# A change to a kernel

A Trainium2 kernel in raw Bass. Each change is traced through the code before it is run; then its result is given, and at the end why.

## The inputs

From the reference program:

~~~python
kernel_name = 'mk_flamingo_gated_d1_seqx_r4_4faa87'
~~~

The reference program's inputs, by name, type and shape:

~~~text
x: float32 [8, 512, 256]
ctx_1024: float32 [8, 512, 256]
g_xattn: float32 [1]
g_ffn: float32 [1]
L0_xattn_wq: float32 [256, 256]
L0_xattn_bq: float32 [256]
L0_xattn_wk: float32 [256, 256]
L0_xattn_bk: float32 [256]
L0_xattn_wv: float32 [256, 256]
L0_xattn_bv: float32 [256]
L0_xattn_wo: float32 [256, 256]
L0_xattn_bo: float32 [256]
L0_xattn_pos_bias: float32 [512, 512]
L0_xattn_gamma: float32 [256]
L0_xattn_beta: float32 [256]
L0_xattn_w1: float32 [256, 1024]
L0_xattn_b1: float32 [1024]
L0_xattn_w2: float32 [1024, 256]
L0_xattn_b2: float32 [256]
L0_ffn_W_r: float32 [256, 256]
L0_ffn_W_k: float32 [256, 256]
L0_ffn_W_v: float32 [256, 256]
L0_ffn_mu_r: float32 [256]
L0_ffn_mu_k: float32 [256]
~~~

## The kernel

This version passes the check below. Parts that the changes do not touch are left out, as marked.

~~~python
from contextlib import ExitStack
import concourse.bass as bass
from concourse import mybir
F32 = mybir.dt.float32
F32R = mybir.dt.float32r
ALU = mybir.AluOpType
ACT = mybir.ActivationFunctionType
AX_X = mybir.AxisListType.X
P = 128
BATCH = 8
T = 512
D = 256
H = 1024
BAND = 64
EPS = 1e-5
TT = T // P
DC = D // P
HC = H // P
NQ = HC // 2
PAIR = 1024
HD = 6
WIN = 2 * P
FAR = 64 + TT
# ... lines 24 to 29 stand in the diff
NVEC = C_GF + 1
def window(j):
    return min(max(j * P - BAND, 0), T - WIN)
def flamingo_gated_block(nc, A_x, A_ctx, A_vec, A_rows, A_far, A_pos, A_wk, A_wq, A_wv, A_wo,
                         A_w1, A_w2, A_fk, A_fr, A_fv, out):
    ctx = ExitStack()
    with ctx:
        def sb(name, cols, dt=F32):
# ... lines 38 to 40 left out
        ident = sb("ident", P)
        vec = sb("vec", NVEC)
        neg_bq = sb("neg_bq", DC)
        gates = sb("gates", 3)
        b1 = sb("b1", HC)
        neg_b1 = sb("neg_b1", HC)
        gamma_t = sb("gamma_t", D)
        beta_t = sb("beta_t", D)
        bo_rows = sb("bo_rows", D)
        gamma_rows = sb("gamma_rows", D)
        bias_rows = sb("bias_rows", D)
        bv_rows = sb("bv_rows", D)
        minus_half, minus_one, eps_col = sb("minus_half", TT), sb("minus_one", TT), sb("eps_col", TT)
        unit_cols = [PAIR] * (NU - 1) + [DC * D]
# ... lines 55 to 58 left out
        tile_rows = sb("tile_rows", TT * FAR, F32R)
        far_c = sb("far_c", T, F32R)
        c_col = sb("c_col", TT)
        sums_r = [sb(f"sums_r{part}", D, F32R) for part in range(2)]
# ... lines 63 to 65 left out
        emb = [sb(f"emb{p}", TT * D) for p in range(2)]
        norm = sb("norm", TT * D)
        emb_hi, emb_lo = sb("emb_hi", DC * T, F32R), sb("emb_lo", DC * T, F32R)
# ... lines 69 to 71 left out
        ek_hi, ek_lo = sb("ek_hi", TT * D, F32R), sb("ek_lo", TT * D, F32R)
        y_hi, y_lo = ek_hi, ek_lo
        ev_hi, ev_lo = sb("ev_hi", TT * D, F32R), sb("ev_lo", TT * D, F32R)
        sq_hi, sq_lo = ev_hi, ev_lo
        res = sb("res", TT * D)
        val = res
        a_rows = [sb(f"a_rows{p}", TT * D) for p in range(2)]
# ... lines 79 to 82 left out
        x_beta = sb("x_beta", TT * D)
        x1 = sb("x1", TT * D)
        xn_t = sb("xn_t", DC * (T + 1))
        x_in = sb("x_in", TT * D)
# ... lines 87 to 89 left out
        far_in = xr[:, 0:2 * TT * FAR]
        xr_hi, xr_lo = hid_hi[0], hid_lo[0]
        out_sb = sb("out_sb", TT * D)
        stage = [hid[0], hid[1], x1, out_sb]
        UNIT_STAGE = [0, 1, 0, 1, 2, 3, 2, 3]
        KINDS = ("head", "mid", "ff", "fin")
# ... lines 96 to 104 left out
        def bank(pair, b=0, n=512):
            o = pair * PAIR + 512 * b
            return ps[:, o:o + n]
# ... lines 108 to 111 left out
        vec_landed, rows_landed, far_landed = sem("vec_landed"), sem("rows_landed"), sem("far_landed")
        tile_rows_done, c_col_done, far_masked, far_turned = (sem("tile_rows_done"), sem("c_col_done"),
                                                              sem("far_masked"), sem("far_turned"))
# ... lines 115 to 121 left out
        w_lo_done = [sem(f"w_lo_done{u}") for u in range(NU)]
# ... lines 123 to 130 left out
        norm_done = {k: sem(f"norm_{k}_done") for k in ("head", "mid", "fin")}
        emb_bo_done, ff_sum_done = sem("emb_bo_done"), sem("ff_sum_done")
        a_scaled_done, a_rows_done = sem("a_scaled_done"), sem("a_rows_done")
        emb_done, emb_turned, emb_hi_done, emb_lo_done = (sem("emb_done"), sem("emb_turned"), sem("emb_hi_done"),
                                                          sem("emb_lo_done"))
        k_done, kmax_done, kbias_done = sem("k_done"), sem("kmax_done"), sem("kbias_done")
        ek_done, v_done, q_done, val_done, exp_q_done = (sem("ek_done"), sem("v_done"), sem("q_done"), sem("val_done"),
                                                         sem("exp_q_done"))
        ek_turned, ek_hi_done, ek_lo_done = sem("ek_turned"), sem("ek_hi_done"), sem("ek_lo_done")
        ev_done, ev_hi_done, ev_lo_done = sem("ev_done"), sem("ev_hi_done"), sem("ev_lo_done")
        den_done, num_done, den_read, recip_done = sem("den_done"), sem("num_done"), sem("den_read"), sem("recip_done")
# ... lines 142 to 146 left out
        beta_w1_done, b1_done = sem("beta_w1_done"), sem("b1_done")
# ... lines 148 to 168 left out
        def tile(ap, a, n=D):
            return ap[:, a * n:(a + 1) * n]
        def low(eng, dst, src, hi, ready, count, done):
            eng.wait_ge(ready, count)
            eng.tensor_tensor(dst, src, f32(hi), ALU.subtract).then_inc(done, 1)
# ... lines 174 to 177 left out
        def y_low(eng, n):
            low(eng, y_lo, y, y_hi, y_hi_done, n + 1, y_lo_done)
        def sq_low(eng, n):
            low(eng, sq_lo, xk, sq_hi, sq_hi_done, n + 1, sq_lo_done)
        def make_emb(eng, n, p):
            eng.wait_ge(ctx_landed, 16 * (n + 1))
            eng.wait_ge(norm_done["head"], TT * (n + 1))
            eng.tensor_tensor(emb[p], x_in, emb[p], ALU.add).then_inc(emb_done, 1)
# ... lines 186 to 212 left out
        HP = [0, 2, 0, 1]
# ... lines 214 to 216 left out
        W1_UNITS = (2, 3)
# ... lines 218 to 233 left out
        def _(sp):
            def batch_dma(sb_tile, dram, n):
                return sb_tile.rearrange("p (b a d) -> p b a d", b=1, a=TT), rows_of(dram, n)
            def load_x(n):
                after(sp, emb_done, n)
                sp.dma_start(*batch_dma(x_in, A_x, n)).then_inc(x_landed, 16)
# ... lines 240 to 252 left out
            sp.dma_start(vec, A_vec).then_inc(vec_landed, 16)
            load_x(1)
            load_ctx(1, 1)
            sp.dma_start(far_in, A_far).then_inc(far_landed, 16)
            for k, row in ((4, bv_rows), (2, bo_rows), (0, gamma_t), (0, gamma_rows), (1, beta_t), (3, bias_rows)):
                sp.dma_start(row, A_rows[:, k * D:(k + 1) * D]).then_inc(rows_landed, 16)
            for u in (2, 3):
                sp.wait_ge(w_lo_done[u - 2], 1)
# ... lines 261 to 266 left out
            for u in (6, 7):
                sp.wait_ge(w_lo_done[u - 2], 1)
# ... lines 269 to 286 left out
        def _(pool):
            def stats(kind, n):
# ... lines 289 to 292 left out
                pool.tensor_tensor(nm[kind], mvs[:, 0], minus_one, ALU.mult).then_inc(ve_done[kind], 1)
# ... lines 294 to 300 left out
                pool.tensor_tensor(nmr[kind], nm[kind], rs[kind], ALU.mult).then_inc(nmr_done[kind], 1)
            def with_row(dst, src, row, op, done):
                r = row.rearrange("p (o d) -> p o d", o=1).to_broadcast([P, TT, D])
# ... lines 304 to 307 left out
            def scale_a(n, p):
# ... lines 309 to 311 left out
                with_row(a_rows[p], norm, gamma_rows, ALU.mult, a_scaled_done)
# ... lines 313 to 315 left out
            def unit_low(u):
                pool.wait_ge(w_hi_done, u + 1)
                pool.tensor_tensor(w_lo[u], stage[UNIT_STAGE[u]], f32(w_hi[u]), ALU.subtract).then_inc(w_lo_done[u], 1)
            def emb_plus_bo(n, p):
                pool.wait_ge(emb_turned, n + 1)
                pool.wait_ge(rows_landed, 16 * 6)
                add_row(emb[p], bo_rows, emb_bo_done)
# ... lines 323 to 326 left out
            def ev_low(n):
                low(pool, ev_lo, val, ev_hi, ev_hi_done, n + 1, ev_lo_done)
            pool.memset(ident, 0.0).then_inc(ident_set, 1)
            pool.wait_ge(ident_set, 1)
            pool.affine_select(out=ident, in_=ident, compare_op=ALU.not_equal, fill=1.0, base=0,
# ... lines 332 to 336 left out
            stats("head", 0)
            for u in range(2):
                v = stage[2 + u].rearrange("p (a j) -> p a j", a=2)
                pool.wait_ge(pos_landed[u], 16)
                pool.affine_select(out=v, in_=v, compare_op=ALU.is_gt, fill=0.0, base=BAND + 2 * u * P,
                                   pattern=[[P, 2], [-1, T]], channel_multiplier=1).then_inc(pos_masked, 1)
                pool.wait_ge(pos_masked, 2 * u + 1)
# ... lines 344 to 360 stand in the diff
                ev_low(i)
                if has(a):
                    delta_of(pool, a)
                    xk_low(pool, a)
                    xr_low(pool, a)
                if has(d):
                    emb_plus_bo(d, 1 - p)
                y_low(pool, i)
                if has(e):
                    stats("head", e)
# ... lines 371 to 389 left out
            pool.tensor_tensor(xk, xk, xk, ALU.mult).then_inc(sq_done, 1)
            stats("fin", b)
        @block.vector
        def _(dve):
            def row_stats(kind, n, src, between=None):
# ... lines 395 to 397 left out
                if between is not None:
# ... lines 399 to 406 left out
            def head_stats(n):
                dve.wait_ge(x_landed, 16 * (n + 1))
                row_stats("head", n, x_in)
            def emb_low(n):
                dve.wait_ge(emb_hi_done, n + 1)
                dve.tensor_tensor(emb_lo, pair(0), f32(emb_hi), ALU.subtract).then_inc(emb_lo_done, 1)
            def key_max(n, src=1):
                dve.wait_ge(k_done, n + 1)
                after(dve, kbias_done, DC * n)
                dve.tensor_reduce(neg_kmax, pair(src).rearrange("p (c t) -> p c t", c=DC), AX_X, ALU.max, negate=True
                                  ).then_inc(kmax_done, 1)
                dve.wait_ge(kmax_done, n + 1)
                after(dve, ek_done, DC * n)
                for c in range(DC):
                    bk = vec[:, C_BK + c:C_BK + c + 1]
                    dve.tensor_scalar(kbias[:, c:c + 1], neg_kmax[:, c:c + 1], bk, bk, ALU.subtract, ALU.add
                                      ).then_inc(kbias_done, 1)
            def pos_max(u):
                dve.wait_ge(pos_masked, 2 * u + 2)
                dve.tensor_reduce(pos_nmax[:, 2 * u:2 * u + 2], stage[2 + u].rearrange("p (a j) -> p a j", a=2), AX_X,
                                  ALU.max, negate=True).then_inc(pos_max_done, 1)
            def keep_values(n, src=1):
                dve.wait_ge(v_done, n + 1)
                after(dve, scaled_done, TT * (n - 1))
                after(dve, norm_done["mid"], TT * n)
                if n == 0:
                    dve.wait_ge(rows_landed, 16 * 6)
                bv = bv_rows.rearrange("p (o d) -> p o d", o=1).to_broadcast([P, TT, D])
                dve.tensor_tensor(val.rearrange("p (a d) -> p a d", a=TT), pair(src).rearrange("p (a d) -> p a d", a=TT),
                                  bv, ALU.add).then_inc(val_done, 1)
            def sum_keys(n):
                after(dve, ek_rows_done, n)
                for c in range(DC):
                    dve.wait_ge(ek_done, DC * n + c + 1)
                    dve.tensor_reduce(tile(ek_sums, c, TT), tile(ek_t, c, T).rearrange("p (j t) -> p j t", j=TT), AX_X,
                                      ALU.add).then_inc(ek_summed, 1)
                dve.wait_ge(ek_summed, DC * (n + 1))
                after(dve, sums_done, 2 * n)
                dve.tensor_copy(ek_rows.rearrange("p (c k r) -> p c k r", c=DC, k=3)[:, :, :, 0:TT],
                                ek_sums.rearrange("p (c k j) -> p c k j", c=DC, k=1).to_broadcast([P, DC, 3, TT])
                                ).then_inc(ek_rows_done, 1)
# ... lines 448 to 450 left out
            def weigh_values(n):
                dve.wait_ge(val_done, n + 1)
                dve.tensor_tensor(val, pair(0), val, ALU.mult).then_inc(ev_done, 1)
            def unit_low(u):
                dve.wait_ge(w_hi_done, u + 1)
                n = unit_cols[u]
                raw, hi, lo = stage[UNIT_STAGE[u]][:, :n], f32(w_hi[u])[:, :n], w_lo[u][:, :n]
                if u in W1_UNITS:
                    k = u - W1_UNITS[0]
                    dve.scalar_tensor_tensor(out=lo, in0=raw, scalar=vec[:, C_GAMMA + k:C_GAMMA + k + 1], in1=hi,
                                             op0=ALU.mult, op1=ALU.subtract).then_inc(w_lo_done[u], 1)
                else:
                    dve.tensor_tensor(lo, raw, hi, ALU.subtract).then_inc(w_lo_done[u], 1)
            def sums_low(n, part):
                dve.wait_ge(sums_hi_done, 2 * n + part + 1)
                r = sums_r[part]
                dve.tensor_tensor(r[64:FAR], bank(2, part, D)[64:FAR], f32(r)[64:FAR], ALU.subtract).then_inc(sums_lo_done, 1)
            def recip(n, c):
                dve.wait_ge(den_done, DC * n + c + 1)
                dve.wait_ge(exp_q_done, DC * n + c + 1)
                if c == 0:
                    dve.wait_ge(ek_turned, n + 1)
                dve.scalar_tensor_tensor(out=tile(y, c, T), in0=tile(gate_q, c, T), scalar=1.0, in1=bank(1, c),
                                         op0=ALU.add, op1=ALU.mult).then_inc(den_read, 1)
                dve.wait_ge(den_read, DC * n + c + 1)
                dve.reciprocal(tile(y, c, T), tile(y, c, T)).then_inc(recip_done, 1)
            def make_y(n):
                for c in range(DC):
                    dve.wait_ge(num_done, DC * n + c + 1)
                    dve.wait_ge(recip_done, DC * n + c + 1)
                    dve.tensor_tensor(tile(y, c, T), bank(2, c), tile(y, c, T), ALU.mult).then_inc(y_done, 1)
            def scale_ff(n):
# ... lines 483 to 487 left out
                for a in range(TT):
                    dve.scalar_tensor_tensor(out=tile(x1_of(n), a), in0=tile(res, a), scalar=mv["ff"][:, 2 * a:2 * a + 1],
                                             in1=gamma_t, op0=ALU.subtract, op1=ALU.mult).then_inc(scaled_done, 1)
            def finish_x1(n):
                dve.wait_ge(rs_done["ff"], n + 1)
                dve.wait_ge(x_beta_done, n + 1)
                for a in range(TT):
                    dve.wait_ge(scaled_done, TT * n + a + 1)
                    dve.scalar_tensor_tensor(out=tile(x1_of(n), a), in0=tile(x1_of(n), a), scalar=rs["ff"][:, a:a + 1],
                                             in1=tile(x_beta, a), op0=ALU.mult, op1=ALU.add).then_inc(x1_done, 1)
# ... lines 498 to 510 left out
            def normalise_tiles(kind, src, tiles):
                dst = x_in if kind == "head" else norm
                for a in tiles:
                    dve.tensor_scalar(tile(dst, a), tile(src, a), rs[kind][:, a:a + 1], nmr[kind][:, a:a + 1],
                                      ALU.mult, ALU.add).then_inc(norm_done[kind], 1)
# ... lines 516 to 524 left out
            def mixed(n, dst, mu, done, chunks):
                for c in chunks:
                    dve.wait_ge(delta_done, DC * n + c + 1)
                    dve.scalar_tensor_tensor(out=tile(dst, c, T), in0=tile(delta_buf(n), c, T), scalar=vec[:, mu + c:mu + c + 1],
                                             in1=xn_t[:, c * (T + 1):c * (T + 1) + T], op0=ALU.mult, op1=ALU.add
# ... lines 530 to 534 left out
            def square(n):
                dve.wait_ge(relu_k_done, n + 1)
                dve.tensor_tensor(xk, xk, pair(key_pair(n)), ALU.mult).then_inc(sq_done, 1)
            def gate_ffn(n, parts=1, h=0):
# ... lines 539 to 542 left out
                dve.scalar_tensor_tensor(out=part(out_of(n)), in0=part(xr_of(n)), scalar=1.0, in1=part(pair(0)),
                                         op0=ALU.add, op1=ALU.mult).then_inc(gated_done, 1)
            def make_out(n, parts=1, h=0):
# ... lines 546 to 548 left out
                dve.scalar_tensor_tensor(out=part(out_of(n)), in0=part(out_of(n)), scalar=gates[:, 1:2],
                                         in1=part(x1_of(n)), op0=ALU.mult, op1=ALU.add).then_inc(out_done, 1)
            def attention_sum(n, p):
# ... lines 552 to 554 left out
                dve.wait_ge(ev_lo_done, n + 1)
# ... lines 556 to 558 left out
            def first_attention_sum():
                dve.wait_ge(emb_bo_done, 1)
                dve.wait_ge(ev_lo_done, 1)
                for h in range(2):
                    dve.wait_ge(*((wo_half_done, 1) if h == 0 else (wo_done, 1)))
                    dve.tensor_tensor(tile(res, h, 2 * D), bank(2, h), tile(emb[0], h, 2 * D), ALU.add
# ... lines 565 to 572 left out
            def a_low(n):
                dve.wait_ge(a_hi_done, DC * (n + 1))
                dve.tensor_tensor(a_lo, pair(2), f32(a_hi), ALU.subtract).then_inc(a_lo_done, 1)
            def make_b1():
                dve.wait_ge(beta_w1_done, 1)
                dve.tensor_tensor(b1, bank(3, 0, HC), vec[:, C_B1:C_B1 + HC], ALU.add).then_inc(b1_done, 1)
                dve.wait_ge(b1_done, 1)
                dve.tensor_scalar(neg_b1, b1, -1.0, None, ALU.mult).then_inc(neg_b1_done, 1)
            def hidden_low(n, q):
                j = NQ * n + q
                after(dve, w2_done, j - 1)
                for b in range(2):
                    m = 2 * q + b
                    dve.wait_ge(hid_shifted, 2 * j + b + 1)
                    dve.scalar_tensor_tensor(out=tile(hid_lo[q % 2], b, T), in0=bank(HP[q], b), scalar=neg_b1[:, m:m + 1],
                                             in1=tile(hid[q % 2], b, T), op0=ALU.max, op1=ALU.subtract
                                             ).then_inc(hid_lo_done, 1)
            dve.memset(ek_rows, 0.0).then_inc(const_set, 1)
            dve.memset(xn_t[:, 0:1], 0.0).then_inc(const_set, 1)
            dve.memset(xn_t[:, T + 1:T + 2], 0.0).then_inc(const_set, 1)
            head_stats(0)
            dve.wait_ge(nmr_done["head"], 1)
            normalise_tiles("head", x_in, range(TT - FIRST_DVE, TT))
            dve.wait_ge(ctx_landed, 16)
            dve.wait_ge(norm_done["head"], TT)
            for h in range(2):
                v = tile(emb[0], h, 2 * D)
# ... lines 600 to 611 stand in the diff
                dve.wait_ge(ew_hi_done, j // 2 * 2 + 2)
                dve.tensor_tensor(tile(ew_lo, j, WIN), ew_window(j), f32(tile(ew_hi, j, WIN)), ALU.subtract
                                  ).then_inc(ew_lo_done, 1)
            keys_low(0)
            dve.wait_ge(far_hi_done, 1)
            dve.tensor_tensor(far_c[32:64], bank(1, 1)[32:64], f32(far_c)[32:64], ALU.subtract).then_inc(far_lo_done, 1)
            keep_values(0, 3)
            sums_low(0, 0)
            weigh_values(0)
            recip(0, 0)
# ... lines 622 to 646 stand in the diff
            def step(i, p):
                a, b, d, e = i - 2, i - 1, i + 1, i + 2
                sums_low(i, 0)
                recip(i, 0)
                sums_low(i, 1)
                if has(a):
                    mix_k(a)
                if has(d):
                    emb_low(d)
# ... lines 656 to 661 left out
                if has(d):
                    key_max(d)
                if i == 1:
                    unit_low(6)
                    unit_low(7)
                if has(e):
                    head_stats(e)
                hidden_low(b, 2)
                if has(d):
                    sum_keys(d)
                attention_sum(i, p)
                hidden_low(b, 3)
# ... lines 674 to 679 left out
                ff_stats(b, lambda: a_low(i))
# ... lines 681 to 683 left out
                hidden_low(i, 0)
                hidden_low(i, 1)
                normalise_fin(b)
                if has(d):
                    keep_values(d)
# ... lines 689 to 692 left out
            hidden_low(b, 2)
# ... lines 694 to 696 left out
            hidden_low(b, 3)
# ... lines 698 to 720 left out
        def _(act):
            def normalise_tile(kind, src, a):
                act.activation(tile(x_in if kind == "head" else norm, a), tile(src, a), ACT.Identity, bias=nmr[kind][:, a:a + 1],
                               scale=rs[kind][:, a:a + 1]).then_inc(norm_done[kind], 1)
            def normalise(kind, n, src):
                if kind == "head":
                    after(act, emb_done, n)
                elif kind == "mid":
                    after(act, fin_turned, DC * (n - 1))
                else:
                    act.wait_ge(mid_turned, most(n + 2, BATCH))
                    act.wait_ge(a_scaled_done, most(n + 2, BATCH))
                act.wait_ge(nmr_done[kind], n + 1)
                for a in range(FIN_DVE if kind == "fin" else 0, TT - FIRST_DVE if kind == "mid" else TT):
                    normalise_tile(kind, src, a)
            def unit_high(u):
                act.wait_ge(unit_landed[u], unit_count(u))
                n = unit_cols[u]
                if u in W1_UNITS:
                    k = u - W1_UNITS[0]
                    act.activation(w_hi[u][:, :n], stage[UNIT_STAGE[u]][:, :n], ACT.Identity,
                                   scale=vec[:, C_GAMMA + k:C_GAMMA + k + 1]).then_inc(w_hi_done, 1)
                else:
                    act.activation(w_hi[u][:, :n], stage[UNIT_STAGE[u]][:, :n], ACT.Copy).then_inc(w_hi_done, 1)
            def emb_high(n):
                act.wait_ge(emb_turned, n + 1)
                act.activation(emb_hi, pair(0), ACT.Copy).then_inc(emb_hi_done, 1)
            def exp_keys(n, src=1):
                act.wait_ge(kbias_done, DC * (n + 1))
                after(act, y_lo_done, n)
                for c in range(DC):
                    act.activation(tile(ek_t, c, T), bank(src, c), ACT.Exp, bias=kbias[:, c:c + 1]).then_inc(ek_done, 1)
            def exp_q(n, src=1):
                act.wait_ge(q_done, n + 1)
                after(act, den_read, DC * n)
                for c in range(DC):
                    act.activation(tile(gate_q, c, T), bank(src, c), ACT.Exp, bias=neg_bq[:, c:c + 1], scale=-1.0
                                   ).then_inc(exp_q_done, 1)
# ... lines 759 to 762 left out
            def sums_high(n, part):
# ... lines 764 to 766 left out
                act.activation(sums_r[part][0:FAR], bank(2, part, D)[0:FAR], ACT.Copy).then_inc(sums_hi_done, 1)
            def ev_high(n):
                act.wait_ge(ev_done, n + 1)
                after(act, fv_done, n - 2)
                act.activation(ev_hi, val, ACT.Copy).then_inc(ev_hi_done, 1)
            def turned_copy(n):
                after(act, xr_done, DC * n)
                for c in range(DC):
                    o = c * (T + 1) + 1
                    act.wait_ge(fin_turned, DC * n + c + 1)
                    act.activation(xn_t[:, o:o + T], bank(2, c), ACT.Copy).then_inc(xn_t_done, 1)
# ... lines 778 to 788 left out
            def tanh_r(n):
                act.wait_ge(fr_done, n + 1)
                act.activation(xr_of(n), pair(2), ACT.Tanh, scale=0.5).then_inc(tanh_r_done, 1)
            def square_high(n):
                act.wait_ge(sq_done, n + 1)
                act.wait_ge(num_done, most(DC * (n + 3), DC * BATCH))
# ... lines 795 to 798 left out
            def a_high(n):
                after(act, w1_done, NQ * n)
                act.wait_ge(mid_turned, n + 1)
                for c in range(DC):
                    act.activation(tile(a_hi, c, T), bank(2, c), ACT.Copy).then_inc(a_hi_done, 1)
            def hidden_high(n, q):
# ... lines 805 to 809 left out
                for b in range(2):
                    m = 2 * q + b
                    act.activation(tile(hid_hi[q % 2], b, T), bank(HP[q], b), ACT.Relu,
                                   bias=b1[:, m:m + 1]).then_inc(hid_hi_done, 1)
                after(act, hid_lo_done, 2 * (j - 1))
                for b in range(2):
                    m = 2 * q + b
                    act.wait_ge(hid_hi_done, 2 * j + b + 1)
                    act.activation(tile(hid[q % 2], b, T), f32(tile(hid_hi[q % 2], b, T)), ACT.Identity,
                                   bias=neg_b1[:, m:m + 1]).then_inc(hid_shifted, 1)
            act.wait_ge(ident_set, 2)
            act.activation(c_col, ident[:, 0:TT], ACT.Tanh).then_inc(c_col_done, 1)
            act.wait_ge(x_landed, 16)
            for u in range(2):
                act.dma_start(stage[2 + u].rearrange("p (a j) -> p a j", a=2),
                              A_pos.rearrange("(a p) j -> p a j", p=P)[:, 2 * u:2 * u + 2]).then_inc(pos_landed[u], 16)
            load_unit(act, 1)
            act.wait_ge(nmr_done["head"], 1)
            for a in range(TT - FIRST_DVE):
                normalise_tile("head", x_in, a)
            unit_high(0)
            emb_high(0)
            act.wait_ge(vec_landed, 16)
            act.activation(neg_bq, vec[:, C_BQ:C_BQ + DC], ACT.Copy, scale=-1.0).then_inc(act_const, 1)
            act.activation(gates[:, 0:1], vec[:, C_GX:C_GX + 1], ACT.Tanh).then_inc(act_const, 1)
            act.activation(gates[:, 2:3], vec[:, C_GF:C_GF + 1], ACT.Tanh).then_inc(act_const, 1)
            for u in range(2):
                act.wait_ge(pos_max_done, u + 1)
                for a in range(2):
                    v = tile(stage[2 + u], a, T)
# ... lines 840 to 855 stand in the diff
            ek_high(0)
            act.wait_ge(far_turned, 1)
            act.activation(far_c[0:FAR], bank(1, 1)[0:FAR], ACT.Copy).then_inc(far_hi_done, 1)
            normalise("head", 1, x_in)
            sums_high(0, 0)
            act.activation(tile_rows, far_in[:, 0:TT * FAR], ACT.Copy).then_inc(tile_rows_done, 1)
            ev_high(0)
            act.wait_ge(v_done, 1)
            emb_high(1)
            act.activation(xk, pair(0), ACT.Copy).then_inc(emb_raw_done, 1)
            sums_high(0, 1)
            unit_high(2)
            unit_high(3)
            unit_high(4)
# ... lines 870 to 881 stand in the diff
            def step(i, p):
                a, b, d, e = i - 2, i - 1, i + 1, i + 2
                if has(d):
                    after(act, v_done, d)
                    emb_high(d)
                sums_high(i, 1)
                if i == 1:
# ... lines 889 to 898 left out
                if has(d):
                    exp_keys(d)
                hidden_high(b, 2)
                if has(e):
                    normalise("head", e, x_in)
                hidden_high(b, 3)
                normalise("mid", i, res)
                a_high(i)
                if has(d):
                    exp_q(d)
                hidden_high(i, 0)
                hidden_high(i, 1)
                normalise("fin", b, x1)
# ... lines 912 to 929 left out
            normalise("fin", b, x1_of(b))
# ... lines 931 to 937 left out
        def _(pe):
            def mm(o, s, m, start, stop):
                return pe.matmul(o, s, m, start=start, stop=stop, skip_group_check=True)
            def turn(dst, src, done, by_chunk=False):
                for c in range(DC):
                    for a in range(TT):
                        last = pe.transpose(bank(dst, c)[:, a * P:(a + 1) * P],
                                            src[:, D * a + c * P:D * a + (c + 1) * P], ident)
                    if by_chunk or c == DC - 1:
                        last.then_inc(done, 1)
            def turn_back(dst, src, done):
                for a in range(TT):
                    for c in range(DC):
                        last = pe.transpose(tile(pair(dst), a)[:, c * P:(c + 1) * P],
                                            src[:, T * c + a * P:T * c + (a + 1) * P], ident)
                last.then_inc(done, 1)
            def unit(u, k):
                return w_hi[u][:, 512 * k:512 * (k + 1)], w_lo[u][:, 512 * k:512 * (k + 1)]
            def channels_out(dst, w, act_hi, act_lo, lo_ready, lo_count, done, hi_ready=None, hi_count=0):
                hi, lo = w
# ... lines 958 to 965 left out
                for c in range(DC):
                    for k in range(DC):
                        last = mm(bank(dst, c), hi[:, D * k + c * P:D * k + (c + 1) * P], tile(act_lo, k, T),
                                  False, k == DC - 1)
                last.then_inc(done, 1)
            def rows_out(dst, w, act_hi, act_lo, lo_ready, lo_count, done, half_done=None, between=None):
                hi, lo = w
# ... lines 973 to 979 left out
                def low_part(tiles):
                    for a in tiles:
                        o = tile(pair(dst), a)
                        for k in range(DC):
                            s = act_lo[:, T * k + a * P:T * k + (a + 1) * P]
                            last = mm(o, s, tile(hi, k), False, a % 2 == 1 and k == DC - 1)
# ... lines 986 to 1000 left out
            def turn_emb(n, p):
                pe.wait_ge(emb_done, n + 1)
                after(pe, ev_done, n)
                turn(0, emb[p], emb_turned)
            def keys(n, dst=1):
                pe.wait_ge(emb_hi_done, n + 1)
                if dst == 1:
                    after(pe, den_read, DC * n)
                channels_out(dst, unit(0, 0), emb_hi, emb_lo, emb_lo_done, n + 1, k_done)
            def queries(n, dst=1, keys_in=1):
                if keys_in != 1:
                    pe.wait_ge(den_read, DC * n)
                elif dst == 1:
                    pe.wait_ge(ek_done, DC * (n + 1))
                    relus_read(NQ * (n - 1))
                channels_out(dst, unit(0, 1), emb_hi, emb_lo, emb_lo_done, n + 1, q_done)
            def values(n, dst=1):
                if dst == 1:
                    pe.wait_ge(exp_q_done, DC * (n + 1))
                rows_out(dst, unit(1, 0), emb_hi, emb_lo, emb_lo_done, n + 1, v_done)
            def turn_keys(n):
                pe.wait_ge(emb_lo_done, n + 1)
                relus_read(NQ * (n - 1) + 1)
                turn_back(0, ek_t, ek_turned)
            def near(dst, c, part, ew, first=False):
                for j in range(TT):
                    o = bank(dst, c)[:, window(j):window(j) + WIN]
                    for w in ew:
                        mm(o, part[:, D * j + c * P:D * j + (c + 1) * P], tile(w, j, WIN),
                           first and j == 0 and w is ew[0], False)
            def weigh(n, part, dst, hi, lo, lo_ready, done, between=None):
                near(dst, 0, hi, (ew_hi, ew_lo), True)
                if part == 0:
                    pe.wait_ge(lo_ready, n + 1)
                    near(dst, 0, lo, (ew_hi,))
                    after(pe, xn_t_done, DC * (n - 1))
                    relus_read(NQ * (n - 1) + 2)
                    pe.wait_ge(ek_rows_done, n + 1)
                    for c in range(DC):
                        last = pe.transpose(bank(2, 0)[0:FAR, c * P:(c + 1) * P], ek_rows[:, 96 * c:96 * c + FAR], ident)
                else:
                    o = bank(2, 1, D)[0:FAR]
                    for p in (hi, lo):
                        if p is lo:
                            pe.wait_ge(lo_ready, n + 1)
                        for j in range(TT):
                            last = mm(o, tile(tile_rows, j, FAR), tile(p, j), p is hi and j == 0, p is lo and j == TT - 1)
                last.then_inc(sums_done, 1)
                if part == 1:
                    near(dst, 0, lo, (ew_hi,))
                    if between is not None:
                        between()
                    pe.wait_ge(sums_lo_done, 2 * n + 2)
                near(dst, 1, hi, (ew_hi, ew_lo), True)
                near(dst, 1, lo, (ew_hi,))
                pe.wait_ge(sums_hi_done, 2 * n + part + 1)
                pe.wait_ge(sums_lo_done, 2 * n + part + 1)
                for c in range(DC):
                    mm(bank(dst, c), sums_r[part][0:FAR, c * P:(c + 1) * P], far_c[0:FAR], False, True).then_inc(done, 1)
            def weigh_first():
                pe.wait_ge(ew_lo_done, TT)
                pe.wait_ge(ek_rows_done, 1)
                for c in range(DC):
                    last = pe.transpose(bank(2, 0)[0:FAR, c * P:(c + 1) * P], ek_rows[:, 96 * c:96 * c + FAR], ident)
                last.then_inc(sums_done, 1)
                pe.wait_ge(ek_hi_done, 1)
                for c in range(DC):
                    near(1, c, ek_hi, (ew_hi, ew_lo), True)
                    pe.wait_ge(ek_lo_done, 1)
                    if c == 0:
                        pe.wait_ge(far_lo_done, 1)
# ... lines 1072 to 1085 stand in the diff
                        pe.wait_ge(a_hi_done, hi_count + k + 1)
                    for b in range(2):
                        m = 2 * q + b
                        for w in (w_hi, w_lo):
                            mm(bank(HP[q], b), w[2 + k][:, m * P:(m + 1) * P], tile(a_hi, k, T), k == 0 and w is w_hi, False)
                pe.wait_ge(a_lo_done, n + 1)
                for b in range(2):
                    m = 2 * q + b
                    for k in range(DC):
                        last = mm(bank(HP[q], b), w_hi[2 + k][:, m * P:(m + 1) * P], tile(a_lo, k, T), False, k == DC - 1)
                last.then_inc(w1_done, 1)
            def add_hidden(n, q):
                r = q % 2
                def add(part, act_part, a, last_part):
                    for b in range(2):
                        m = 2 * q + b
                        s = act_part[:, T * b + a * P:T * b + (a + 1) * P]
                        for w in part:
                            o = mm(tile(pair(3), a), s, tile(w[4 + m // 4], m % 4),
                                   q == 0 and a % 2 == 0 and b == 0 and part is hi_lo and w is w_hi,
# ... lines 1106 to 1114 left out
                for a in range(TT):
                    last = add(hi_only, hid_lo[r], a, True)
                    if q == NQ - 1 and a == TT // 2 - 1:
                        last.then_inc(ff_half_done, 1)
                last.then_inc(w2_done, 1)
# ... lines 1120 to 1123 left out
            def ffn_k(n):
                pe.wait_ge(emb_lo_done, most(n + 4, BATCH))
                channels_out(key_pair(n), unit(6, 0), xk_hi, xk_lo, xk_lo_done, n + 1, fk_done, xk_hi_done, DC * n)
            def ffn_r(n):
                pe.wait_ge(y_done, most(DC * (n + 3), DC * BATCH))
                pe.wait_ge(xn_t_done, DC * (n + 1))
                pe.wait_ge(xr_hi_done, n + 1)
                rows_out(2, unit(6, 1), xr_hi, xr_lo, xr_lo_done, n + 1, fr_done)
            def ffn_v(n, between=None):
                pe.wait_ge(sq_hi_done, n + 1)
                relus_read(most(NQ * (n + 1) + 3, NQ * BATCH))
# ... lines 1135 to 1140 stand in the diff
                    for a in range(2 * h, 2 * h + 2):
                        last = pe.transpose(bank(0, c)[:, a * P:(a + 1) * P],
                                            emb[0][:, D * a + c * P:D * a + (c + 1) * P], ident)
            last.then_inc(emb_turned, 1)
# ... lines 1145 to 1150 stand in the diff
                for a in range(TT):
                    lo, hi = max(a * P, w), min((a + 1) * P, w + WIN)
                    if lo < hi:
                        r = lo - a * P
                        src = stage[2 + a // 2][:, T * (a % 2) + j * P:T * (a % 2) + (j + 1) * P]
                        o = ew_window(j)[:, lo - w:hi - w]
                        if hi - lo == P:
                            last = pe.transpose(o, src, ident)
                        else:
# ... lines 1160 to 1198 stand in the diff
                a, b, d = i - 2, i - 1, i + 1
                pe.wait_ge(ek_hi_done, i + 1)
                pe.wait_ge(val_done, i + 1)
                weigh(i, 0, 1, ek_hi, ek_lo, ek_lo_done, den_done)
                if has(d):
                    turn_emb(d, 1 - p)
                pe.wait_ge(ev_hi_done, i + 1)
                pe.wait_ge(sums_lo_done, 2 * i + 1)
                weigh(i, 1, 2, ev_hi, ev_lo, ev_lo_done, num_done, lambda: add_hidden(b, 1))
                if has(a):
                    if a == 0:
                        for u in (6, 7):
                            pe.wait_ge(w_lo_done[u], 1)
                    ffn_k(a)
                if has(d):
                    keys(d)
# ... lines 1215 to 1217 left out
                pe.wait_ge(emb_lo_done, most(b + 3, BATCH))
# ... lines 1219 to 1222 left out
                rows_out(2, unit(1, 1), y_hi, y_lo, y_lo_done, i + 1, wo_done)
                pe.wait_ge(ek_done, most(DC * (b + 3), DC * BATCH))
                pe.wait_ge(den_read, most(DC * (b + 2), DC * BATCH))
# ... lines 1226 to 1232 left out
                if has(d):
                    queries(d)
# ... lines 1235 to 1239 left out
                if has(d):
                    values(d)
                    turn_keys(d)
# ... lines 1243 to 1250 left out
            pe.wait_ge(den_read, DC * BATCH)
# ... lines 1252 to 1265 left out
_SHAPE = (BATCH, T, D)
def kernel(x, ctx_1024, g_xattn, g_ffn, L0_xattn_wq, L0_xattn_bq, L0_xattn_wk, L0_xattn_bk, L0_xattn_wv, L0_xattn_bv,
# ... lines 1268 to 1274 left out
    vec = np.concatenate([columns(v) for v in (L0_xattn_bq, L0_xattn_bk, L0_xattn_gamma, L0_xattn_beta,
# ... lines 1276 to 1300 left out
~~~

## The check

Each version is built for the chip and then run in the instruction-level simulator with its race detector on. The run must end, and the outputs must be finite and agree with the reference within bounds. A version can fail by a data race, a semaphore race, a deadlock, NaN or inf, wrong values, a read of memory that it has not written, or a refusal by the build. The simulator fills memory that was never written with NaN and refuses most reads of bytes that still belong to an earlier tile.

## Change 1, to the kernel above

~~~diff
--- before.py
+++ after.py
@@ -24,6 +24,7 @@
 FIN_DVE = 3
 FIRST_DVE = 2
 NU = 8
+WARM = 24
 C_BQ, C_BK, C_GAMMA, C_BETA, C_MUR, C_MUK, C_B1 = range(0, 7 * DC, DC)
 C_GX = C_B1 + HC
 C_GF = C_GX + 1
@@ -344,17 +345,22 @@
                 pool.affine_select(out=v, in_=v, compare_op=ALU.is_gt, fill=0.0, base=BAND - 2 * u * P,
                                    pattern=[[-P, 2], [1, T]], channel_multiplier=-1).then_inc(pos_masked, 1)
             stats("head", 1)
+            pool.wait_ge(far_landed, 16)
+            pool.wait_ge(c_col_done, 2)
+            for a in range(TT):
+                v = tile(far_in, TT + a, FAR)
+                pool.tensor_scalar(v, v, c_col[:, a:a + 1], None, ALU.mult).then_inc(far_masked, 1)
             emb_plus_bo(0, 0)
             make_emb(pool, 1, 1)
             ev_low(0)
             low(pool, emb_lo, xk, emb_hi, emb_raw_done, 1, emb_lo_done)
             unit_low(4)
-            emb_plus_bo(1, 1)
-            unit_low(5)
             stats("mid", 0)
             scale_a(0, 0)
             stats("head", 2)
             make_emb(pool, 2, 0)
+            emb_plus_bo(1, 1)
+            unit_low(5)
             pool.wait_ge(dve_const, 4)
             def step(i, p):
                 a, b, d, e = i - 2, i - 1, i + 1, i + 2
@@ -600,12 +606,12 @@
                 dve.tensor_tensor(v, tile(x_in, h, 2 * D), v, ALU.add
                                   ).then_inc(*((emb_half_done, 1) if h == 0 else (emb_done, 1)))
             unit_low(0)
+            emb_low(0)
             pos_max(0)
-            emb_low(0)
+            key_max(0)
             pos_max(1)
+            unit_low(1)
             head_stats(1)
-            key_max(0)
-            unit_low(1)
             dve.wait_ge(const_set, 3)
             sum_keys(0)
             for j in range(TT):
@@ -622,25 +628,25 @@
             sums_low(0, 1)
             recip(0, 1)
             make_y(0)
+            unit_low(2)
+            y_low(dve, 0)
             make_b1()
-            y_low(dve, 0)
-            unit_low(2)
+            unit_low(3)
             first_attention_sum()
             key_max(1)
             normalise_mid(0)
-            unit_low(3)
-            a_low(0)
-            head_stats(2)
-            sum_keys(1)
-            hidden_low(0, 0)
             dve.wait_ge(act_const, 3)
             dve.tensor_tensor(bias_rows, bias_rows, beta_t, ALU.add).then_inc(dve_const, 1)
             dve.tensor_scalar(gamma_t, gamma_t, gates[:, 0:1], None, ALU.mult).then_inc(dve_const, 1)
             dve.wait_ge(dve_const, 2)
             dve.tensor_scalar(beta_t, beta_t, gates[:, 0:1], None, ALU.mult).then_inc(dve_const, 1)
             dve.tensor_scalar(gates[:, 1:2], gates[:, 2:3], 0.5, None, ALU.mult).then_inc(dve_const, 1)
+            a_low(0)
+            head_stats(2)
+            sum_keys(1)
+            hidden_low(0, 0)
             hidden_low(0, 1)
-            keep_values(1)
+            keep_values(1, 3)
             keys_low(1)
             weigh_values(1)
             dve.wait_ge(dve_const, 4)
@@ -840,16 +846,11 @@
                     act.activation(v, v, ACT.Exp, bias=pos_nmax[:, 2 * u + a:2 * u + a + 1]).then_inc(pos_exp_done, 1)
                 if u == 0:
                     unit_high(1)
+                    exp_keys(0)
             act.wait_ge(c_col_done, 1)
             act.activation(c_col, pos_nmax, ACT.Exp).then_inc(c_col_done, 1)
-            exp_keys(0)
             act.wait_ge(act_const, 1)
             exp_q(0, 3)
-            act.wait_ge(far_landed, 16)
-            act.wait_ge(c_col_done, 2)
-            for a in range(TT):
-                v = tile(far_in, TT + a, FAR)
-                act.activation(v, v, ACT.Identity, scale=c_col[:, a:a + 1]).then_inc(far_masked, 1)
             for j in range(TT):
                 act.wait_ge(pos_turned, j // 2 + 1)
                 act.activation(tile(ew_hi, j, WIN), ew_window(j), ACT.Copy).then_inc(ew_hi_done, 1)
@@ -870,12 +871,12 @@
             unit_high(5)
             y_high(0)
             normalise("mid", 0, res)
+            exp_q(1, 0)
+            a_high(0)
             exp_keys(1)
-            a_high(0)
-            exp_q(1, 3)
-            normalise("head", 2, x_in)
             hidden_high(0, 0)
             hidden_high(0, 1)
+            normalise("head", 2, x_in)
             ek_high(1)
             sums_high(1, 0)
             ev_high(1)
@@ -1072,14 +1073,33 @@
                     near(1, c, ek_lo, (ew_hi,))
                     pe.wait_ge(sums_lo_done, 1)
                     mm(bank(1, c), sums_r[0][0:FAR, c * P:(c + 1) * P], far_c[0:FAR], False, True).then_inc(den_done, 1)
-            def fold_beta():
+            def fold_beta(m):
+                for k in range(DC):
+                    last = mm(bank(3, 0)[:, m:m + 1], stage[UNIT_STAGE[W1_UNITS[k]]][:, m * P:(m + 1) * P],
+                              vec[:, C_BETA + k:C_BETA + k + 1], m == 0 and k == 0, m == HC - 1 and k == DC - 1)
+                return last
+            def keys_and_beta():
+                hi, lo = unit(0, 0)
+                pe.wait_ge(emb_hi_done, 2)
+                pe.wait_ge(den_read, DC)
+                pe.wait_ge(val_done, 1)
                 for k in range(DC):
                     pe.wait_ge(unit_landed[W1_UNITS[k]], unit_count(W1_UNITS[k]))
-                for m in range(HC):
+                m = 0
+                for k in range(DC):
+                    for c in range(DC):
+                        for r in (hi, lo):
+                            mm(bank(1, c), r[:, D * k + c * P:D * k + (c + 1) * P], tile(emb_hi, k, T),
+                               k == 0 and r is hi, False)
+                            last = fold_beta(m)
+                            m += 1
+                last.then_inc(beta_w1_done, 1)
+                pe.wait_ge(emb_lo_done, 2)
+                for c in range(DC):
                     for k in range(DC):
-                        last = mm(bank(3, 0)[:, m:m + 1], stage[UNIT_STAGE[W1_UNITS[k]]][:, m * P:(m + 1) * P],
-                                  vec[:, C_BETA + k:C_BETA + k + 1], m == 0 and k == 0, m == HC - 1 and k == DC - 1)
-                last.then_inc(beta_w1_done, 1)
+                        last = mm(bank(1, c), hi[:, D * k + c * P:D * k + (c + 1) * P], tile(emb_lo, k, T),
+                                  False, k == DC - 1)
+                last.then_inc(k_done, 1)
             def hidden(n, q, hi_count=None):
                 for k in range(DC):
                     if hi_count is not None:
@@ -1135,6 +1155,8 @@
                 rows_out(0, unit(7, 0), sq_hi, sq_lo, sq_lo_done, n + 1, fv_done,
                          fv_half_done if n >= BATCH - 2 else None, between)
             pe.wait_ge(ident_set, 2)
+            for _ in range(WARM):
+                mm(bank(3, 1)[:, 0:P], ident, ident, True, True)
             for h in range(2):
                 pe.wait_ge(*((emb_half_done, 1) if h == 0 else (emb_done, 1)))
                 for c in range(DC):
@@ -1145,6 +1167,8 @@
             pe.wait_ge(w_lo_done[0], 1)
             keys(0)
             queries(0, 3)
+            pe.wait_ge(ek_done, DC)
+            turn_keys(0)
             pe.wait_ge(pos_exp_done, TT)
             for j in range(TT):
                 w = window(j)
@@ -1160,39 +1184,35 @@
                             last = mm(o, src, ident[:, r:r + hi - lo], True, True)
                 if j % 2 == 1:
                     last.then_inc(pos_turned, 1)
-            pe.wait_ge(ek_done, DC)
-            turn_keys(0)
+            pe.wait_ge(exp_q_done, DC)
+            pe.wait_ge(w_lo_done[1], 1)
+            values(0, 3)
             pe.wait_ge(far_masked, TT)
             for a in range(TT):
                 last = pe.transpose(bank(1, 1)[0:FAR, a * P:(a + 1) * P], tile(far_in, TT + a, FAR), ident)
             last.then_inc(far_turned, 1)
-            pe.wait_ge(exp_q_done, DC)
-            pe.wait_ge(w_lo_done[1], 1)
-            values(0, 3)
             weigh_first()
-            turn_emb(1, 1)
             pe.wait_ge(ev_hi_done, 1)
             pe.wait_ge(sums_lo_done, 1)
             pe.wait_ge(tile_rows_done, 1)
-            weigh(0, 1, 2, ev_hi, ev_lo, ev_lo_done, num_done)
-            pe.wait_ge(val_done, 1)
-            fold_beta()
+            weigh(0, 1, 2, ev_hi, ev_lo, ev_lo_done, num_done, lambda: turn_emb(1, 1))
+            keys_and_beta()
             pe.wait_ge(y_hi_done, 1)
             rows_out(2, unit(1, 1), y_hi, y_lo, y_lo_done, 1, wo_done, wo_half_done)
-            keys(1)
+            queries(1, 0)
             pe.wait_ge(b1_done, 1)
-            queries(1, 3)
+            values(1, 3)
             pe.wait_ge(norm_done["mid"], TT)
             turn(2, norm, mid_turned)
             for u in W1_UNITS:
                 pe.wait_ge(w_lo_done[u], 1)
-            pe.wait_ge(emb_lo_done, 2)
+            pe.wait_ge(exp_q_done, DC * 2)
             hidden(0, 0, 0)
             hidden(0, 1)
             pe.wait_ge(ek_done, DC * 2)
-            values(1)
             turn_keys(1)
             pe.wait_ge(w_lo_done[4], 1)
+            pe.wait_ge(val_done, 2)
             add_hidden(0, 0)
             pe.wait_ge(w_lo_done[5], 1)
             def step(i, p):
~~~

### Trace

1. Hunks in order.
 - `WARM = 24` is added.
 - Pool: masking of `far_in` (`tensor_scalar` by `c_col`, `far_masked`) moves here from ACT. `emb_plus_bo(1, 1)` and `unit_low(5)` move behind `make_emb(pool, 2, 0)`.
 - DVE start: `emb_low(0)`, `key_max(0)` and `unit_low(1)` move. `key_max(0)` now stands before `pos_max(1)` and `head_stats(1)`.
 - DVE middle: `unit_low(2)`, `unit_low(3)` and the gate constants move up, and `keep_values(1, 3)` reads pair 3.
 - ACT: `exp_keys(0)` moves into the `u == 0` trip, the far masking goes, and `exp_q(1, 0)` reads pair 0.
 - PE: warm-up matmuls to bank(3, 1), `turn_keys(0)` and `values(0, 3)` earlier, `turn_emb(1, 1)` inside `weigh`, `keys_and_beta`, `queries(1, 0)`, `values(1, 3)`, and new waits on `exp_q_done` and `val_done`.

2. Warm-up: `mm(bank(3, 1)[:, 0:P], ident, ident, True, True)` follows `pe.wait_ge(ident_set, 2)`, so `ident` is complete. The output is 128 fp32 columns in one bank. The next writer of pair 3 is `queries(0, 3)` on the same engine, whose bank start clears the bits. PSUM writes land in issue order on TensorE, as the Trainium skill's PSUM page states. No one reads the warm-up data.

3. Far masking on Pool. It waits `far_landed` 16 and `c_col_done` 2, and the second increment is the Exp that writes the final `c_col`. Operands are SBUF, which Pool can reach. ACT loses its own `far_landed` wait, yet later reads `far_in[:, 0:TT * FAR]` into `tile_rows`. Is that read ordered? ACT first waits `far_turned` 1, PE gave it after `far_masked` 4, and Pool gave that after `far_landed` 16. The chain is whole.

4. Does Pool's new wait close a cycle? `c_col_done` 2 needs ACT through `exp_keys(0)`, thus `kbias_done` 2, thus `k_done` 1, thus `emb_lo_done` 1 and `w_lo_done[0]`. `pos_max(1)` needs `pos_masked` 4, which Pool gave earlier. Pool's `stats("head", 1)` needs `head_stats(1)`, after `unit_low(1)`, which needs `unit_high(1)`, which ACT issues before `exp_keys(0)`. No link returns to Pool's later work.

5. `key_max(0)` earlier: what does it read? `neg_kmax`, pair 1 and `bk = vec[:, C_BK + c:C_BK + c + 1]`. `vec` is written by `sp.dma_start(vec, A_vec).then_inc(vec_landed, 16)`. `key_max` has no wait on `vec_landed`, and none stands in DVE's prologue.
 The waits ahead of it on other engines or DMAs are now `x_landed` 16, `nmr_done`, `ctx_landed` 16, `norm_done` 4, `w_hi_done` 1, `emb_hi_done` 1, `pos_masked` 2 and `k_done` 1.
 ACT waits `vec_landed` only after `unit_high(0)` and `emb_high(0)`, so `w_hi_done` 1 and `emb_hi_done` 1 carry nothing about `vec`. PE's `keys(0)` rests on those plus `emb_lo_done` and `w_lo_done[0]`, both from DVE before this point. Pool's masks wait on `pos_landed`.

6. What ordered it before? `head_stats(1)` stood ahead of `key_max(0)` and waits `x_landed` 32. That is the DMA of `load_x(1)`, issued on SP directly after the `vec` DMA. It was the only printed wait there on anything SP issued at or after `vec`. The Trainium skill's DMA page says completion is not FIFO per issuing engine, so even that was a thin link, but a queue-ordered model could accept it. In the new order `key_max(0)` and `pos_max(1)` precede `head_stats(1)`, and `x_landed` 32 comes too late. The DMA write of `vec` and the DVE read of columns `C_BK` and `C_BK + 1` (2 and 3) therefore have no ordering wait. The left-out part of `row_stats` runs only for head 0 before this read, hence before ACT's `vec_landed` wait matters.

7. `weigh(0, 1, ..., lambda: turn_emb(1, 1))`: the lambda runs after `sums_done` is raised and before `sums_lo_done` 2 is awaited. ACT needs `emb_turned` 2 before `sums_high(0, 1)`, so the lambda supplies it in time. Pair 0 is free because `turn_emb` waits `ev_done` 1, given by `weigh_values(0)`, the last reader.

8. `keys_and_beta`: the loops give 2 x 2 x 2 = 8 trips, so `m` runs 0 to 7, equal to `HC`. Bank(3, 0) starts once at m = 0, k = 0. Later columns find clear bits and overwrite, then accumulate. Banks (1, 0) and (1, 1) start at k = 0 with `hi`. Pair 1 is free by `den_read` 2 and pair 3 by `val_done` 1. Raw stages are covered by `unit_landed`.

9. `queries(1, 0)` takes no branch wait, because `keys_in` is 1 and `dst` is 0. Readers of pair 0 are `emb_high(1)` and the `xk` copy. PE has waited `emb_lo_done` 2, which Pool raised after `emb_raw_done` 1, behind both reads. `hidden(0, 0)` writes pair 0 again after `exp_q_done` 4.

10. `values(1, 3)` follows `b1_done` 1, so the folded beta has been read. `add_hidden(0, 0)` to pair 3 follows `val_done` 2. `keep_values(1, 3)` needs `hidden_low(0, 1)`, and `hidden(0, 1)` precedes that wait on PE, so nothing circles.

11. Pool's `unit_low(5)` now follows `make_emb(pool, 2, 0)`. SP waits `w_lo_done[5]` before unit 7. Whether the loads for element 2 come before that wait lies in left-out SP lines, so no claim rests on it. The DVE constants keep `act_const` 3 and `dve_const` 2 ahead of their reads, and `unit_low(2)`/`unit_low(3)` wait `w_hi_done` 3 and 4.

12. Weighing: the banks, counts and flags traced above hold. The fault found is step 5: `key_max(0)` reads `vec` with no path from `vec_landed`, after its move ahead of `head_stats(1)`. It is met at the first batch element, before any later hazard. If the DMA lands early the numbers stay right, so a report by the race detector is the expected form. The remaining doubt is how strictly the detector treats a DMA that finished long before. Forecast: a data race on `vec`.

Verdict before the run: it fails with a data race (chance of passing: 42 in 100).

### Result

The version failed with a data race.

~~~text
RaceCondition: Single-core race (core 0)
READ(vec) without proper synchronization with prior op WRITE(vec) that updates vec_landed to 16, but this READ only waited on vec_landed >= 0. The prior op is SDMA packets on HWDGE queue of SP (qSPDynamicHW) engines 0,1,2,3,4,5,6,7,8,9,10,11,12,13,14,15 (#4 on engine 0).
Prior Instruction I-56 :  SP DMACopy out=[dt.float32@vec_set:[[22, 128], [1, 22]]] in=[dt.float32@in_vec_set:[[22, 128], [1, 22]]] queue=qSPDynamicHW mode=Copy oob_is_err=True cce_op=AluOpType.bypass single_packet=False ant_dge_precooked=True  update:S[vec_landed]+=16
Current Instruction I-701 : DVE TensorScalarPtr wait:S[kmax_done]>=1 out=[dt.float32@kbias_set:[[2, 128], [1, 1]]] in=[dt.float32@neg_kmax_set:[[2, 128], [1, 1]], dt.float32@vec_set+2:[[22, 128], [1, 1]], dt.float32@vec_set+2:[[22, 128], [1, 1]]] op0=AluOpType.subtract reverse0=False op1=AluOpType.add reverse1=False apply_transpose=False is_tensor_scalar_addr=False is_scalar_tensor_tensor=False is_tensor_tensor_scan=False negate_second_output=False  update:S[kbias_done]++1
~~~

## Trying a fix

Step 5 found this fault. The READ I-701 is the `kbias` `tensor_scalar` of `key_max(0)`, at `vec_set+2`; the WRITE I-56 raises `vec_landed` to 16, and DVE counts 0 of it. DVE needs its own wait ahead of `key_max(0)`, which keeps the new order.

~~~diff
--- before.py
+++ after.py
@@ -609,4 +609,5 @@
             emb_low(0)
             pos_max(0)
+            dve.wait_ge(vec_landed, 16)
             key_max(0)
             pos_max(1)
~~~

The full count of 16 orders the `vec` DMA before both `C_BK` reads and every later DVE read. ACT waits on the same count before it starts the position exponentials, and PE reads `C_BETA` only after `den_read`, so no further cover is needed there. The new wait should close no cycle. What remains is a second fault behind the first, such as Pool's later `unit_low(5)` against left-out SP loads. Chance of passing: 82 in 100.

The patched version passed the check.

The pass confirms that the wait cures the fault at the first batch element, and that the kernel as changed meets the check; the patched version was not run on a chip. `key_max(0)` and `pos_max(1)` keep their new places. The wait also holds the `tensor_reduce` into `neg_kmax`, which does not read `vec`; it would fit as well directly before the `tensor_scalar`.

## Why change 1 failed

The rule comes from the Trainium skill's DMA page: a transfer has landed only when its semaphore holds the full completion count, so a reader needs a chain of waits back to that count, or to another event that is ordered after the whole transfer. Before the change the wait in `head_stats(1)` on the later load of `load_x(1)` is likely what protected the read. A chip could read a stale bias too, because nothing there orders the DMA before the read; not run.

The trace in hindsight. The forecast before the run was right. Step 5 decided it and holds, with step 6 on the lost cover. Step 6's "thin link" is unsettled: the page's counterexample is a later transfer on fewer engines, while a semaphore write lands after every earlier write of its own engine. The message gives `vec` all 16 engines; if `load_x(1)` also uses 16, its full count covers `vec`, but `rows_of` is not printed. Step 6 also rests on left-out lines of `row_stats`; for the new order the message bears it out, since it finds no wait that covers the load of `vec`. The result settles step 12's doubt about the detector's strictness. The patched version passed, so the check sees no fault in what steps 2 to 4 and 7 to 11 trace.

To carry over. When a read moves earlier on its engine, list the waits it leaves behind, including a wait on another, later DMA of the same queue that covered the operand's load without naming its semaphore.
